# A change to a kernel

A Trainium2 kernel in raw Bass. Each change is traced through the code before it is run; then its result is given, and at the end why.

## The inputs

The reference program's inputs, by name, type and shape:

~~~text
L0_attn_x: float32 [4, 1024, 128]
L0_attn_w_q: float32 [128, 128]
L0_attn_w_k: float32 [128, 128]
L0_attn_w_v: float32 [128, 128]
L0_ffn_wg: float32 [128, 8]
L0_ffn_W: float32 [8, 128, 128]
L0_ffn_b: float32 [8, 128]
L1_attn_Wu: float32 [128, 128]
L1_attn_bu: float32 [128]
L1_attn_Wv: float32 [128, 128]
L1_attn_bv: float32 [128]
L1_attn_W1: float32 [64, 64]
L1_attn_b1: float32 [64]
L1_attn_W2: float32 [64, 64]
L1_attn_b2: float32 [64]
L1_attn_W3: float32 [64, 128]
L1_attn_b3: float32 [128]
L1_attn_Wo: float32 [128, 128]
L1_attn_bo: float32 [128]
L1_ffn_Wg: float32 [128, 8]
L1_ffn_W1: float32 [8, 128, 256]
L1_ffn_b1: float32 [8, 256]
L1_ffn_W2: float32 [8, 256, 128]
L1_ffn_b2: float32 [8, 128]
~~~

## The kernel

This version passes the check below. Parts that the changes do not touch are left out, as marked.

~~~python
from contextlib import ExitStack
import numpy as np
import concourse.bass as bass
from concourse import mybir
F32 = mybir.dt.float32
BF16 = mybir.dt.bfloat16
I32 = mybir.dt.int32
ALU = mybir.AluOpType
ACT = mybir.ActivationFunctionType
X = mybir.AxisListType.X
P = 128
D = 128
B, L = 4, 1024
T = B * L
NT = T // P
# ... lines 16 to 23 left out
HT = NT // 2
# ... lines 25 to 40 left out
def _const_columns():
    at = 0
    for name, n in (("ident", P), ("before", P), ("mask", P), ("rank", E), ("e_cap", E),
                    ("carry", E * NT), ("carry_half", E * HT), ("decay", J), ("minus_half", J), ("tile_no", TILES1H),
                    ("token", NT), ("token2", NT), ("token2b", NT)):
        CONST[name] = (at, at + n)
        at += n
    return at
# ... lines 49 to 141 left out
PAIRS1 = TILES1 // 2
# ... lines 143 to 146 left out
def projections_at(n):
    at = {1: [(0, 1)]}
    for b in range(1, B):
        at[J * b - 4] = [(b, 0)]
        at[J * b - 2] = [(b, 1)]
    return at.get(n, [])
# ... lines 153 to 156 left out
BV_AT, BU_AT, BO_AT = 0, D, 2 * D
NBIAS = 3 * D
PRELUDE = -3
VU_ORDER = (0, 1, 2, 3, 8, 9, 10, 11, 4, 5, 12, 13, 6, 7, 14, 15)
FORWARD_AT, INVERSE_AT, BACK_AT = (None, 4), (0, 8), (14, 21)
# ... lines 162 to 165 left out
SCATTER_IN_PRELUDE, SCATTER_PIECES = 12, 2
# ... lines 167 to 172 left out
def conv_at(r):
# ... lines 174 to 179 left out
    for h in range(HALF):
        at = INVERSE_AT[h]
        if at <= r < at + NC // 2:
            return [("inv", NC * h + 2 * (r - at) + u) for u in range(2)]
        k = r - BACK_AT[h]
        if 0 <= k <= 4:
            return ([("yt", 4 * h + k)] if k < 4 else []) + ([("wo", 4 * h + k - 1)] if k else [])
    return []
def two_layer_kernel(nc, x_in, cst_in, rope_in, fw_in, iv_in, pe_in, wqk_in, wvg_in, w0_in, b0_in,
                     fsmall_in, wv_in, wu_in, wg1_in, bvuo_in, wo_in,
                      w12_in, out):
    ctx = ExitStack()
    with ctx:
        def sb(name, shape, dt=F32):
            return ctx.enter_context(nc.sbuf_tensor(name, shape, dt))
        def ps(name, shape):
            return ctx.enter_context(nc.psum_tensor(name, shape, F32))
        def sem(name):
            return ctx.enter_context(nc.semaphore(name))
        slots0 = nc.dram_tensor("slots0", (SLOTS0, ROWW), F32, kind="Internal").ap()
        slots1 = nc.dram_tensor("slots1", (SLOTS1, ROWW), F32, kind="Internal").ap()
        moe0 = nc.dram_tensor("moe0", (T, D), F32, kind="Internal").ap()
        moe1 = nc.dram_tensor("moe1", (2 * T, D), F32, kind="Internal").ap()
        xres = sb("xres", [P, NT, D])
        row = sb("row", [P, NT, ROWW])
        xT = sb("xT", [P, T])
        cst = sb("cst", [P, NCONST])
        identb = sb("identb", [P, P], BF16)
        beforeb = sb("beforeb", [P, P], BF16)
        maskb = sb("maskb", [P, P], BF16)
        onesb = sb("onesb", [P, P], BF16)
        w0 = sb("w0", [P, E, D])
        bias = sb("bias", [P, NBIAS])
        biasb = sb("biasb", [P, NBIAS], BF16)
        pickb = sb("pickb", [P, P], BF16)
        w12 = sb("w12", [P, E, W_COLS])
        ring = sb("ring", [P, W_RING * W_COLS])
        wv = sb("wv", [P, D])
        wu = sb("wu", [P, D])
        wg1 = sb("wg1", [P, E])
        wo = sb("wo", [P, D])
        mats = sb("mats", [P, NC, 4, P])
        hspec = sb("hspec", [P, NC, 2, D])
        hspec0 = sb("hspec0", [P, 2, 2, D])
        pair_w = [ring[:, 2 * n * W_COLS:2 * (n + 1) * W_COLS].rearrange("p (n h) -> p n h", h=W_COLS) for n in range(RING_PAIRS)]
        stats = sb("stats", [P, NT, 6])
        mv = sb("mv", [P, NT, 2])
        rstd = sb("rstd", [P, NT])
        veps = sb("veps", [P, NT])
        nbias = veps
        xs = sb("xs", [P, UNROLL, ROWW])
# ... lines 231 to 240 stand in the diff
        m2 = sb("m2", [P, NT])
        best = sb("best", [P, NT])
        gate0 = sb("gate0", [P, NT])
        gate1 = sb("gate1", [P, NT])
        gate2 = sb("gate2", [P, NT])
        em2 = sb("em2", [P, NT])
        slot0 = sb("slot0", [P, NT], I32)
        slot1 = sb("slot1", [P, NT], I32)
        slot2 = sb("slot2", [P, NT], I32)
        cnt_i = sb("cnt_i", [P, E], I32)
        cnt_t = sb("cnt_t", [P, E], I32)
        ntile = sb("ntile", [P, E])
        ctile = sb("ctile", [P, E])
        base = sb("base", [P, E])
        ones8 = sb("ones8", [P, E])
        ecnt = sb("ecnt", [1, TILES1H])
        expert = sb("expert", [1, TILES1], I32)
        WORK = 17408
        work = sb("work", [P, WORK])
        place = [0]
        def part(n, shape=None, **kw):
            a = work[:, place[0]:place[0] + n]
            place[0] += n
            assert place[0] <= WORK
            return a.rearrange(shape, **kw) if shape else a
        rope = part(2 * L, "p (a m) -> p a m", a=2)
        wqk = part(4 * D, "p (a e) -> p a e", a=4)
        wvg = part(VGW)
        vsb = part(NT * D, "p (i d) -> p i d", d=D)
        negmax = part(NT)
        rsum = part(NT)
        rrec = part(NT)
        y0 = part(J * D, "p (j d) -> p j d", d=D)
        qk = [part(2 * L, "p (a m) -> p a m", a=2) for _ in range(2)]
        rtmp = part(2 * 512, "p (a m) -> p a m", a=2)
        prob = [part(L) for _ in range(2)]
        pT = [part(L, "p (j q) -> p j q", q=P) for _ in range(2)]
        hx, ht, hg, pe_sb = (w12[:, :, :].rearrange("p e h -> p (e h)")[:, n * L:(n + 1) * L] for n in range(4))
        y0_groups = [y0, *(ring[:, n * J * D:(n + 1) * J * D].rearrange("p (j d) -> p j d", d=D) for n in range(2)), y0]
        fw_small = ring[:, 0:2 * FO + D + 2]
        filt_v, filt_spec = ys, hspec
# ... lines 282 to 291 left out
        spec = [a.rearrange("p (c a w) -> p c a w", a=2, w=W) for a in (spec0, xT[:, :])]
        yT = spec0
        moe_back = [xT[:, n * 1024:(n + 1) * 1024].rearrange("p (i k d) -> p i k d", k=2, d=D) for n in range(NT // 8)]
# ... lines 295 to 305 left out
        S = [ps(f"psS{n}", [P, 2, 512]) for n in range(2)]
        TP = [ps(f"psT{n}", [P, 512]) for n in range(2)]
        O = [ps(f"psO{n}", [P, 512]) for n in range(2)]
        SB = [S[0][:, 0, :], S[0][:, 1, :], S[1][:, 0, :], S[1][:, 1, :]]
# ... lines 310 to 326 left out
        def over_e(a, n=NT):
            return a[:, 0:n].unsqueeze(1).to_broadcast([P, E, n])
        def over_i(name, n=NT):
            return col(name).unsqueeze(2).to_broadcast([P, E, n])
# ... lines 331 to 387 left out
        o_done = sem("o_done")
# ... lines 389 to 392 left out
        e_y = [sem(f"e_y{l}") for l in range(2)]
# ... lines 394 to 396 left out
        e_ha = sem("e_ha")
# ... lines 398 to 426 left out
        issued = sem("issued")
        T_USES, O_USES = [], []
        for n in range(NT):
            T_USES += [("p", n, c) for c in range((n % J + 4) // 4)]
            if n == FILT_RADIX_AT - 1:
                T_USES += [("h", 0), ("h", 1)]
            if n in (FILT_DFT_AT, FILT_DFT_AT + 1):
                T_USES += [("f", 2 * (n - FILT_DFT_AT) + u) for u in range(2)]
            if n:
                O_USES.append(("o", n - 1))
            T_USES += [("x", e) for e in expert0_at(n)]
            O_USES += [("y", e) for e in expert0_at(n - 1)]
            if gates_at(n):
                g = GATES_AT.index(n)
                T_USES += [("t", 2 * g), ("t", 2 * g + 1)]
                O_USES.append(("g", g))
            if n == COUNTS_AT:
                O_USES.append(("c", 1))
        O_USES.append(("o", NT - 1))
        T_AT = {use: u for u, use in enumerate(T_USES)}
        O_AT = {use: u for u, use in enumerate(O_USES)}
        SECOND = [n for n in range(NT) if n % J >= 4]
        def t_bank(*use):
            return TP[T_AT[use] % 2]
        def o_bank(*use):
            return O[O_AT[use] % 2]
        def pt_full_at(n, c):
            return sum(use[0] == "p" for use in T_USES[:T_AT[("p", n, c)] + 1])
        def wait_emptied(eng, uses, u):
            if u < 2:
                return
            kind, n, *c = uses[u - 2]
            if kind == "p":
                eng.wait_ge(*((pt_dve, SECOND.index(n) + 1) if c[0] else (pt_act, n + 1)))
            elif kind == "c":
                eng.wait_ge(rt, routing_step(n - 1, R1_CUM))
            else:
                if kind == "t":
                    n += 2 * B
                if kind == "h":
                    n = 4 * n + 3
                eng.wait_ge({"h": filt_v_done, "x": e_xT[0], "f": fs_free, "t": tr_free, "g": lg1_done, "o": o_done, "y": e_ys[0]}[kind], n + 1)
        C_USES = [use for r in range(PRELUDE, PAIRS1) for use in conv_at(r)]
        C_AT = {use: u for u, use in enumerate(C_USES)}
        def c_bank(*use):
            return SB[C_AT[use] % 4]
        def wait_c_emptied(eng, *use):
            if C_AT[use] < 4:
                return
            kind, n = C_USES[C_AT[use] - 4]
            if kind == "rc":
                eng.wait_ge(rt, routing_step(n - 1, R1_CUM))
            else:
                done = {"vu": uv_taken, "t": tr_free, "g": lg1_done, "fw": x_free, "inv": b_free, "yt": yt_free, "wo": wo_done}
                eng.wait_ge(done[kind], n + 1 + (2 * B if kind == "t" else 0))
        S_USES = [("pr", 0), ("pr", 1), ("s", 0)]
        for n in range(NT):
            for b, h in projections_at(n):
                S_USES += [("pr", 4 * b + 2 * h + u) for u in range(2)]
            if n + 1 < NT:
                S_USES.append(("s", n + 1))
            if n in FILT_AT:
                S_USES.append(("f", FILT_AT.index(n)))
        LAST_S, seen = {}, {}
        for use in S_USES:
# ... lines 492 to 497 stand in the diff
            tt, stt = eng.tensor_tensor, eng.scalar_tensor_tensor
            def did(ins):
                ins.then_inc(steps, 1)
                count[0] += 1
                return count[0]
            def after(step):
                eng.wait_ge(steps, step)
            p_, m_ = pm_[:, 0], pm_[:, 1]
            if count[0]:
                after(count[0])
            s1 = did(tt(p_, v[:, 0:4], v[:, 4:8], ALU.add))
            yield
            s2 = did(tt(m_, v[:, 0:4], v[:, 4:8], ALU.subtract))
            yield
            after(s1)
            did(tt(a[:, 1], p_[:, 0:2], p_[:, 2:4], ALU.subtract))
            yield
            s4 = did(tt(uv_[:, 0], p_[:, 0:2], p_[:, 2:4], ALU.add))
            yield
            after(s2)
            did(tt(uv_[:, 1, 0], m_[:, 1], m_[:, 3], ALU.subtract))
            yield
            s8 = did(tt(uv_[:, 1, 1], m_[:, 1], m_[:, 3], ALU.add))
            yield
            after(s4)
            did(tt(a[:, 0, 0], uv_[:, 0, 0], uv_[:, 0, 1], ALU.add))
            yield
            did(tt(a[:, 0, 1], uv_[:, 0, 0], uv_[:, 0, 1], ALU.subtract))
            yield
            s11 = did(stt(ej_[:, 0], m_[:, 2:4], RC, v[:, 0:2], ALU.mult, ALU.add))
            yield
            s12 = did(stt(ej_[:, 1], p_[:, 2:4], RC, v[:, 4:6], ALU.mult, ALU.add))
            yield
            after(s8)
            did(stt(a[:, 2], uv_[:, 1], RC, m_[:, 0:3:2], ALU.mult, ALU.add))
            yield
            s10 = did(stt(a[:, 3], uv_[:, 1], -RC, m_[:, 0:3:2], ALU.mult, ALU.add))
            yield
            after(s12)
            did(stt(v[:, 0:2], m_[:, 2:4], -RC, v[:, 0:2], ALU.mult, ALU.add))
            yield
# ... lines 539 to 562 left out
        def _(sp):
# ... lines 564 to 594 left out
            for n in range(TILES0):
# ... lines 596 to 598 left out
                if n == RING[0] - 1:
                    for a, b in [(w12[:, e, :], w12_in[e]) for e in range(E)] + [
                            (wv[:, :], wv_in), (wu[:, :], wu_in), (wg1[:, :], wg1_in), (wo[:, :], wo_in)]:
# ... lines 602 to 650 left out
        def _(pool):
# ... lines 652 to 675 left out
            def second_ids(h, g):
                at = slice(HT * h + 8 * g, HT * h + 8 * g + 8)
                pool.wait_ge(sent1[g], 16 * HT // 2 * (h + 1))
                pool.tensor_copy(ids[:, at], col("token2b").bitcast(I32)[:, at]).then_inc(ids_done, 1)
# ... lines 680 to 685 left out
            def send_back(l, n, dst, bound):
# ... lines 687 to 689 left out
                pool.indirect_dma_start(
                    dst[:, :], bass.IndirectOffsetOnAxis(ap=row_slots[l][m][:, D:ROWW].bitcast(I32), axis=0),
                    ys[:, n % UNROLL, :], None, bounds_check=bound, oob_is_err=False,
# ... lines 693 to 738 left out
            for p in range(PAIRS1):
                for n in (2 * p, 2 * p + 1):
                    send_back(1, n, moe1, 2 * T - 1)
                for j in range(SCATTER_PIECES):
                    at = SCATTER_IN_PRELUDE + SCATTER_PIECES * p + j
                    if at < 2 * HT:
                        dispatch_second(at)
        @block.scalar
        def _(act):
# ... lines 748 to 752 left out
            def take_transposes(k0):
                for u in range(2):
                    act.wait_ge(tr_full, k0 + u + 1)
                    act.activation(xT[:, 512 * ((k0 + u) % 8):512 * ((k0 + u) % 8) + 512], TP[u][:, :],
                                   ACT.Copy).then_inc(tr_free, 1)
            def take_values(g):
                take_transposes(2 * g)
                for u in range(4):
# ... lines 761 to 763 left out
                    pv = O[n % 2][:, 0:2 * VGW].rearrange("p (i w) -> p i w", w=VGW)
# ... lines 765 to 789 left out
            def filter_class0():
                act.wait_ge(fs_free, 4)
                for a in range(2):
                    act.activation(hspec0[:, a, :, :], hspec[:, 0, a, :].unsqueeze(1).to_broadcast([P, 2, D]),
# ... lines 794 to 797 left out
            def split_bias(k):
# ... lines 799 to 801 left out
                act.activation(biasb[PARTS[k], :], bias[PARTS[k], :], ACT.Copy).then_inc(split_done, 1)
# ... lines 803 to 823 left out
            def take_transposed(u, bank):
                act.wait_ge(tr_full, 2 * B + u + 1)
                act.activation(xT[:, 512 * u:512 * u + 512], bank[:, :], ACT.Copy).then_inc(tr_free, 1)
# ... lines 827 to 846 left out
            for n in range(NT):
# ... lines 848 to 858 left out
                    for u in range(2):
                        filter_spectrum(2 * (n - FILT_DFT_AT) + u)
                if n == FILT_DFT_AT + 2:
                    filter_class0()
                if 0 <= n - SPLIT_AT < 2 * len(PARTS) and (n - SPLIT_AT) % 2 == 0:
                    split_bias((n - SPLIT_AT) // 2)
                for g, part in NORM_AT.get(n, []):
                    norm_rows(g, part)
                if gates_at(n):
                    g = GATES_AT.index(n)
                    for u in (2 * g, 2 * g + 1):
                        take_transposed(u, t_bank("t", u))
                    take_gates(g, o_bank("g", g))
                if n == COUNTS_AT - 1:
                    routing_exp(0)
                if n == COUNTS_AT:
                    second_exp(0)
                for e in expert0_at(n):
                    act.wait_ge(e_t[0], e + 1)
                    if e >= 2:
                        act.wait_ge(e_y[0], e - 1)
                    act.activation(xsT0[e % 2], t_bank("x", e)[:, :], ACT.Copy).then_inc(e_xT[0], 1)
            def take_projection(u):
                act.wait_ge(uvg_full, u + 1)
                if u == 8:
                    act.wait_ge(y0_used, NT)
                unit = VU_ORDER[u]
                q = unit % 8
                b, j = divmod(4 * q, J)
                o = vv[b // 2][:, j:j + 4, (b % 2) * D:(b % 2 + 1) * D] if unit < 8 else uu[:, 4 * q:4 * q + 4, :]
                act.activation(o, c_bank("vu", u).rearrange("p (t d) -> p t d", d=D), ACT.Copy).then_inc(uv_taken, 1)
            def take_inverse(v):
                act.wait_ge(b_full, v + 1)
                act.activation(spec[v // NC][:, v % NC, :, :].rearrange("p a w -> p (a w)"),
                               c_bank("inv", v), ACT.Copy).then_inc(b_free, 1)
            def take_y(q):
                act.wait_ge(yt_full, q + 1)
                act.activation(yT[:, 512 * q:512 * q + 512], c_bank("yt", q), ACT.Copy).then_inc(yt_free, 1)
            def take_rows(p):
                act.wait_ge(e_t[1], p + 1)
                if p >= 2:
                    act.wait_ge(e_h, p - 1)
# ... lines 901 to 915 stand in the diff
                        take_projection(k)
                    if kind == "t":
                        take_transposed(k, c_bank("t", k))
                    if kind == "g":
                        take_gates(k, c_bank("g", k))
                        routing_exp(1)
                    if kind == "rc":
                        second_exp(1)
                    if kind == "inv":
# ... lines 925 to 934 stand in the diff
                    i = HT + 4 * m + t
                    last = act.activation(moe_back[m][:, t, 1, :], moe_back[m][:, t, 1, :], ACT.Copy,
                                          scale=gate2[:, i:i + 1])
                last.then_inc(gated2, 1)
        @block.tensor
        def _(pe):
            def mm(o, lhsT, rhs, start=True, stop=True):
                return pe.matmul(o, lhsT, rhs, start=start, stop=stop)
            def keep_running(bank, n):
                for _ in range(n):
                    mm(bank[:, :].rearrange("p (t q) -> p t q", q=P), identb[:, :],
                       beforeb[:, :].unsqueeze(1).to_broadcast([P, 4, P]))
            def transpose_tokens(k):
                for u in range(2):
                    n = 2 * k + u
                    if n >= 2:
                        pe.wait_ge(tr_free, n - 1)
                    for q in range(4):
                        i = 4 * (n % 8) + q
                        pe.wait_ge(xn_done, NT * (k // B) + i + 1)
                        last = pe.transpose(TP[u][:, q * P:(q + 1) * P], row[:, i, 0:D], ident)
                    last.then_inc(tr_full, 1)
            def values_and_gates(g):
                for u in range(4):
                    n = 4 * g + u
                    pe.wait_ge(tr_free, 2 * g + u // 2 + 1)
                    if n >= 2:
                        pe.wait_ge(vg_free, n - 1)
                    for q in range(2):
                        i = 2 * n + q
                        last = mm(O[n % 2][:, q * VGW:(q + 1) * VGW], xT[:, i * P:(i + 1) * P], wvg)
                    last.then_inc(vg_full, 1)
            def routing_counts(k, bank):
                half = k - 1 if k else None
                pe.wait_ge(rt, routing_step(half, R1_OH) if k else R0_OH)
                n = E * (HT if k else NT)
                mm(bank[:, 0:n], beforeb[:, :], one_hots(half))
                mm(bank[:, n:2 * n], onesb[:, :], one_hots(half)).then_inc(rt_mm, 1)
            def filter_layer(k):
                if k == 1:
                    wait_scores_bank(("f", k))
                    keep_running(S[0][:, 0, :], WARM_FILTER)
                if k:
                    pe.wait_ge(f_dve, 2 * k)
                if k < 2:
                    wait_scores_bank(("f", k))
                    for h in range(2):
                        r = (pe_sb[0:FO, :], hg[0:FO, :])[k][:, 512 * h:512 * h + 512]
                        last = mm(S[0][0:FO, h, :], (f1w, f2w)[k], r)
                else:
                    pe.wait_ge(twos_done, 1)
                    for j in range(J):
                        if j % 4 == 0:
                            wait_emptied(pe, T_USES, T_AT[("h", j // 4)])
                        last = mm(t_bank("h", j // 4)[:, (j % 4) * P:(j % 4) * P + P], hg[0:FO + 1, j * P:(j + 1) * P], f3w)
                last.then_inc(f_full, 1)
            def dft(o, a, c, s):
                for n in range(2):
                    mm(o[n], mats[:, c, 2 * n, :], a[:, 0, :], stop=False)
                    last = mm(o[n], mats[:, c, 2 * n + 1, :], a[:, 1, :], start=False)
# ... lines 995 to 1002 left out
            def project(b, h):
                for u in (2 * h, 2 * h + 1):
# ... lines 1005 to 1007 left out
                    for a in range(2):
                        last = mm(slot[:, a, :], wqk[:, 2 * (u % 2) + a, :],
                                  xT[:, b * L + 512 * (u // 2):b * L + 512 * (u // 2) + 512])
                    last.then_inc(pr_full, 1)
            def scores(n):
# ... lines 1013 to 1017 left out
                for c in range((i + 4) // 4):
                    w = min(512, (i + 1) * P - 512 * c)
                    diagonal = c == i // 4
                    last = mm(S[n % 2][:, c, 0:w], q, qk[b % 2][:, 1, 512 * c:512 * c + w], stop=not diagonal)
                    if diagonal:
                        last = mm(S[n % 2][:, c, w - P:w], identb[:, :], maskb[:, :], start=False)
                last.then_inc(s_full, 1)
            def wait_scores_bank(use):
                before = LAST_S[use]
                if before is not None:
                    kind, n = before
                    pe.wait_ge(*{"pr": (rope_mul, 2 * n + 2), "s": (exp_done, n + 1), "f": (f_act, 3 * n + 1)}[kind])
# ... lines 1030 to 1041 left out
            def weigh_values(n):
# ... lines 1043 to 1045 left out
                for j in range(i + 1):
                    if j == 4:
                        pe.wait_ge(pt_dve, SECOND.index(n) + 1)
                    last = mm(o_bank("o", n)[:, 0:D], pT[n % 2][:, j, :], vsb[:, b * J + j, :], start=j == 0, stop=j == i)
# ... lines 1050 to 1055 left out
            def gates(g, bank):
                pe.wait_ge(l1_w_loaded, 16 * N_L1W)
                for i in range(J * g, J * g + J):
                    pe.wait_ge(tr_free, 2 * B + i // 4 + 1)
                    last = mm(bank[:, (i % J) * E:(i % J) * E + E], xT[:, i * P:(i + 1) * P], wg1[:, :])
# ... lines 1061 to 1068 left out
            def expert0_out(e):
# ... lines 1070 to 1072 left out
                for t in range(GROUP):
                    last = mm(o_bank("y", e)[:, t * D:(t + 1) * D], xsT0[e % 2][:, t * P:(t + 1) * P], w0[:, e, :])
                last.then_inc(e_y[0], 1)
# ... lines 1076 to 1079 left out
                values_and_gates(g)
                if g == 1:
                    pe.wait_ge(rope_loaded, 32)
                    project(0, 0)
            pe.wait_ge(casts_done, 3)
            pe.wait_ge(ones_done, 2)
            scores(0)
            pe.wait_ge(vg_free, 16)
            keep_running(O[0], WARM_COUNTS)
            routing_counts(0, O[0])
            pe.wait_ge(filt_loaded, 32)
            for n in range(NT):
                for b, h in projections_at(n):
                    project(b, h)
                if n + 1 < NT:
                    scores(n + 1)
                if n in FILT_AT:
                    filter_layer(FILT_AT.index(n))
                transpose_probs(n)
                if n == FILT_RADIX_AT - 1:
                    filter_layer(2)
                if n in (FILT_DFT_AT, FILT_DFT_AT + 1):
                    for u in range(2):
                        filter_spectrum(2 * (n - FILT_DFT_AT) + u)
                if n == 1:
                    pe.wait_ge(rt, R0_CUM)
                if n:
                    weigh_values(n - 1)
                for e in expert0_at(n):
                    expert0_rows(e)
                for e in expert0_at(n - 1):
                    expert0_out(e)
                if gates_at(n):
                    g = GATES_AT.index(n)
                    for u in (2 * g, 2 * g + 1):
                        wait_emptied(pe, T_USES, T_AT[("t", u)])
                        transpose_norms(u, t_bank("t", u))
                    wait_emptied(pe, O_USES, O_AT[("g", g)])
                    if g == 0:
                        keep_running(o_bank("g", g), WARM_GATES)
                    gates(g, o_bank("g", g))
                if n == COUNTS_AT:
# ... lines 1122 to 1136 stand in the diff
            pe.wait_ge(pick_done, 4)
            def forward(u):
                if u % NC == 0:
                    pe.wait_ge(rad, RAD_F * (u // NC + 1))
                pe.wait_ge(*((mats_loaded[u % NC], 32) if u >= NC else (fw_loaded, 16)))
                wait_c_emptied(pe, "fw", u)
                o = c_bank("fw", u)
                dft([o[:, 0:W], o[:, W:2 * W]], spec[u // NC][:, u % NC, :, :], u % NC, x_full)
            def inverse(v):
                hf, c = divmod(v, NC)
                pe.wait_ge(y_ready, v + 1)
                pe.wait_ge(mats_loaded[c], (16, 48)[hf])
                wait_c_emptied(pe, "inv", v)
                o = c_bank("inv", v)
                dft([o[:, 0:W], o[:, W:2 * W]], spec[hf][:, c, :, :], c, b_full)
            def transpose_y(q):
                if q % 4 == 0:
                    pe.wait_ge(conv_done, 2 * (q // 4) + 2)
                wait_c_emptied(pe, "yt", q)
                for t in range(4):
                    b, j = divmod(4 * q + t, J)
                    last = pe.transpose(c_bank("yt", q)[:, t * P:(t + 1) * P],
                                        vv[b // 2][:, j, (b % 2) * D:(b % 2 + 1) * D], ident)
                last.then_inc(yt_full, 1)
# ... lines 1161 to 1171 stand in the diff
                    pe.wait_ge(e_xT[1], p)
                for t in range(2):
                    n = 2 * p + t
                    pe.wait_ge(xs_loaded[n % RING[1]], turn(1, n))
                    last = pe.transpose(TP[0][:, t * P:(t + 1) * P], row_slots[1][n % RING[1]][:, 0:D], ident)
# ... lines 1177 to 1188 stand in the diff
                if p >= 2:
                    pe.wait_ge(e_ys[1], p - 1)
                else:
                    pe.wait_ge(o_done, NT)
# ... lines 1193 to 1205 stand in the diff
                    if kind == "t":
                        wait_c_emptied(pe, "t", k)
                        transpose_norms(k, c_bank("t", k))
                    if kind == "g":
                        wait_c_emptied(pe, "g", k)
                        gates(k, c_bank("g", k))
                    if kind == "rc":
                        wait_c_emptied(pe, "rc", k)
                        keep_running(c_bank("rc", k), WARM_COUNTS_2)
                        routing_counts(k, c_bank("rc", k))
                    if kind == "fw":
                        forward(k)
                    if kind == "inv":
                        inverse(k)
                    if kind == "yt":
# ... lines 1221 to 1230 stand in the diff
            def norm_stats(k):
                g = k % B
                if k < B:
                    dve.wait_ge(x_loaded[g], 16)
                for i in range(J * g, J * g + J):
                    dve.bn_stats(stats[:, i, :], xres[:, i, :]).then_inc(stats_done, 1)
                dve.wait_ge(stats_done, J * (k + 1))
                for i in range(J * g, J * g + J):
                    dve.bn_aggr(mv[:, i, :], stats[:, i, :]).then_inc(aggr_done, 1)
            def norm_rows(k, a=0, n=J):
                g = k % B
                dve.wait_ge(rstd_done, J * k + a + n)
                for i in range(J * g + a, J * g + a + n):
                    ts(row[:, i, 0:D], xres[:, i, :], mv[:, i, 0:1], rstd[:, i:i + 1], ALU.subtract,
                       ALU.mult).then_inc(xn_done, 1)
            def filter_cubic(k):
                dve.wait_ge(f_act, 3 * k + 2)
                stt(ht[0:FO, :], ht[0:FO, :], 1.0, hx[0:FO, :], ALU.add, ALU.mult).then_inc(f_dve, 1)
            def filter_gelu(k):
                dve.wait_ge(f_act, 3 * k + 3)
                stt(hg[0:FO, :], hg[0:FO, :], 1.0, hx[0:FO, :], ALU.add, ALU.mult).then_inc(f_dve, 1)
            n_rt = [0]
            def rstep(ins):
                ins.then_inc(rt, 1)
                n_rt[0] += 1
                yield
                dve.wait_ge(rt, n_rt[0])
            def best_expert(half, n):
                src, rel, score = logits(half), table(REL, half), table(SCORE, half)
                yield from rstep(dve.tensor_reduce(m1[:, 0:n], ei(src), X, ALU.max))
                yield from rstep(tt(rel[:, :, :], src[:, :, :], over_e(m1, n), ALU.subtract))
                yield from rstep(stt(score[:, :, :], rel[:, :, :], 0.0, over_i("rank", n), ALU.is_ge, ALU.mult))
                yield from rstep(dve.tensor_reduce(best[:, 0:n], ei(score), X, ALU.max))
                yield from rstep(tt(table(OH1, half)[:, :, :], score[:, :, :], over_e(best, n), ALU.is_equal))
            def inverse_sum(half, n, gate):
                yield from rstep(dve.tensor_reduce(best[:, 0:n], ei(table(EXPL, half)), X, ALU.add))
                yield from rstep(dve.reciprocal(gate, best[:, 0:n]))
            def earlier_tokens(k, half, n, bank):
                cum, score = flat(table(CUM, half)), flat(table(SCORE, half))
                dve.wait_ge(rt_mm, k + 1)
                before, total = bank[:, 0:E * n], bank[:, E * n:2 * E * n]
                yield from rstep(dve.tensor_tensor_scan(cum, col("carry_half" if k else "carry"), total, 0.0, ALU.mult, ALU.add))
                yield from rstep(tt(score, cum, total, ALU.subtract))
                yield from rstep(tt(score, score, before, ALU.add))
            def routing0():
# ... lines 1276 to 1281 left out
                yield from earlier_tokens(0, None, NT, O[0])
# ... lines 1283 to 1288 left out
            def routing1(h, bank):
                rel, score, oh1, oh2 = table(REL, h), table(SCORE, h), table(OH1, h), table(OH2, h)
                at = slice(HT * h, HT * h + HT)
# ... lines 1292 to 1304 left out
                yield from inverse_sum(h, HT, gate1[:, at])
                yield from rstep(tt(gate2[:, at], em2[:, 0:HT], gate1[:, at], ALU.mult))
# ... lines 1307 to 1314 left out
                yield from rstep(stt(score[:, :, :], base[:, :].unsqueeze(2).to_broadcast([P, E, HT]), float(P), score[:, :, :],
                                     ALU.mult, ALU.add))
                for o, onehot, m in ((slot1, oh1, m1), (slot2, oh2, m2)):
                    yield from rstep(tt(flat(rel), flat(score), flat(onehot), ALU.mult))
                    yield from rstep(dve.tensor_reduce(m[:, 0:HT], ei(rel), X, ALU.add))
                    dve.tensor_copy(o[:, at], m[:, 0:HT]).then_inc(slot1_ready, 1)
                yield from rstep(tt(ecmp[:, :, :], ctile[0:1, :].unsqueeze(1).to_broadcast([1, TILES1H, E]),
                                    cst[0:1, CONST["tile_no"][0]:CONST["tile_no"][1]].unsqueeze(2).to_broadcast([1, TILES1H, E]), ALU.is_le))
# ... lines 1323 to 1408 left out
            dve.memset(pickb[:, :], 0.0).then_inc(pick_done, 1)
            dve.wait_ge(pick_done, 1)
            for r in (0, 32, 64):
                dve.memset(pickb[r:r + 1, :], 1.0).then_inc(pick_done, 1)
# ... lines 1413 to 1453 left out
            def attention_row(n):
                dve.wait_ge(o_full, n + 1)
                dve.wait_ge(rrec_done, n + 1)
                stt(xres[:, n, :], o_bank("o", n)[:, 0:D], rrec[:, n:n + 1], xres[:, n, :], ALU.mult,
                    ALU.add).then_inc(o_done, 1)
            def expert0_bias(e):
# ... lines 1460 to 1462 left out
                dve.wait_ge(e_y[0], e + 1)
                tt(ys[:, GROUP * (e % 2):GROUP * (e % 2 + 1), :], o_bank("y", e)[:, :].rearrange("p (t d) -> p t d", d=D),
                   y0[:, e, :].unsqueeze(1).to_broadcast([P, GROUP, D]), ALU.add).then_inc(e_ys[0], 1)
            def add_experts(i):
                g, j = divmod(i, J)
                dve.wait_ge(y0_loaded[g], 16)
                dve.wait_ge(o_done, i + 1)
# ... lines 1470 to 1490 left out
            for n in range(NT):
# ... lines 1492 to 1512 left out
                if 0 <= n - SPLIT_AT < 2 * len(PARTS) - 1 and (n - SPLIT_AT) % 2:
                    k = (n - SPLIT_AT + 1) // 2
                    dve.wait_ge(split_done, k)
                    tt(bias[PARTS[k], :], bias[PARTS[k], :], biasb[PARTS[k], :], ALU.subtract).then_inc(split_sub, 1)
# ... lines 1517 to 1528 left out
            def product(u):
# ... lines 1530 to 1534 left out
                for a in range(2):
                    shape, x_ = ([P, 2, 2, D], "p (a b d) -> p a b d") if c == 0 else ([P, 4, D], "p (a d) -> p a d")
                    kw = dict(a=2, d=D) if c == 0 else dict(d=D)
                    h_ = hspec0[:, a, :, :].unsqueeze(2) if c == 0 else hspec[:, c, a, :].unsqueeze(1)
                    o_ = t_[a].rearrange("p a w -> p (a w)").rearrange(x_, **kw)
                    tt(o_, c_bank("fw", u).rearrange(x_, **kw), h_.to_broadcast(shape), ALU.mult).then_inc((pmul, x_free)[a], 1)
                dve.wait_ge(pmul, u + 1)
                dve.wait_ge(x_free, u + 1)
                y = spec[hf][:, c]
                tt(y[:, 0], t_[0][:, 0], t_[1][:, 1], ALU.subtract)
                tt(y[:, 1], t_[0][:, 1], t_[1][:, 0], ALU.add).then_inc(y_ready, 1)
            def radix_back(hf):
                dve.wait_ge(y_ready, NC * (hf + 1))
                dve.wait_ge(b_free, NC * (hf + 1))
                yield from radix_inverse(spec[hf], vv[hf])
                for b in range(2 * hf, 2 * hf + 2):
                    v_ = vv[hf][:, :, (b % 2) * D:(b % 2 + 1) * D]
                    tt(v_, v_, uu[:, J * b:J * b + J, :], ALU.mult).then_inc(conv_done, 1)
                    yield
            def first_sums():
                for b in range(2):
                    dve.wait_ge(back_a_loaded[b], 16)
                    dve.wait_ge(wo_done, 4)
                    for k, gate in enumerate((gate1, gate2)):
                        if k:
                            dve.wait_ge(sums_a, 2 * J * b + J)
                        for j in range(J):
                            i = J * b + j
                            stt(xres[:, i, :], moe_back_a[b][:, j, k, :], gate[:, i:i + 1], xres[:, i, :], ALU.mult,
                                ALU.add).then_inc(sums_a, 1)
                            yield
            def radix_passes():
                dve.wait_ge(uv_taken, 4)
                yield from radix_forward(dve, rad, n_rad, vv[0], spec[0], pm, ej, uv)
                dve.wait_ge(uv_taken, 16)
                yield from radix_forward(dve, rad, n_rad, vv[1], spec[1], pm, ej, uv)
                for hf in range(HALF):
                    yield from radix_back(hf)
            def add_y(q):
                dve.wait_ge(wo_full, q + 1)
                r_ = xres[:, 4 * q:4 * q + 4, :]
                tt(r_, c_bank("wo", q).rearrange("p (t d) -> p t d", d=D), r_, ALU.add).then_inc(wo_done, 1)
            def expert1_out(p):
                m = 2 * p % UNROLL
                for n in (2 * p, 2 * p + 1):
# ... lines 1580 to 1586 stand in the diff
            take(passes, RADIX_FIRST)
            take(second_routing, R1_OH)
            take(passes, RAD_F - RADIX_FIRST)
            finish(second_routing)
            dve.wait_ge(hspec_done, 4)
            for c in range(NC):
                product(c)
# ... lines 1594 to 1605 stand in the diff
            assert next(passes, None) is None
            finish(sums)
            for m in range(NT // 8):
                dve.wait_ge(back_loaded[m], 16)
                q = NT // 8 + m
                r_ = xres[:, 4 * q:4 * q + 4, :]
                for t in range(4):
                    i = 4 * q + t
                    last = stt(xres[:, i, :], moe_back[m][:, t, 0, :], gate1[:, i:i + 1], xres[:, i, :], ALU.mult, ALU.add)
                last.then_inc(out_a, 1)
                dve.wait_ge(out_a, m + 1)
                dve.wait_ge(gated2, m + 1)
                tt(r_, r_, moe_back[m][:, :, 1, :], ALU.add).then_inc(out_ready, 1)
def kernel(**inputs):
    import concourse.bacc as bacc
    from concourse.bass_utils import run_bass_kernel_spmd
    a = {k: np.asarray(v) for k, v in inputs.items()}
    fw, iv = dft_matrices()
    wq, wk = a["L0_attn_w_q"], a["L0_attn_w_k"]
    swap = np.arange(D) ^ 1
    args = {
        "x": a["L0_attn_x"],
        "cst": constants(),
        "rope": rope_tables(),
        "fw": fw,
        "iv": iv,
        "pe": position_table(),
        "wqk": np.concatenate([wq.T, wq[swap].T, wk.T, wk[swap].T], 1),
        "wvg": np.concatenate([a["L0_attn_w_v"].T, a["L0_ffn_wg"]], 1),
        "w0": a["L0_ffn_W"].transpose(2, 0, 1),
        "b0": a["L0_ffn_b"],
        "fsmall": np.concatenate([
            np.pad(np.concatenate([a["L1_attn_W1"], a["L1_attn_W2"]], 1), ((0, 1), (0, 0))),
            np.concatenate([a["L1_attn_W3"], a["L1_attn_b3"][None]], 0),
            np.pad(np.stack([a["L1_attn_b1"], a["L1_attn_b2"]], 1), ((0, 1), (0, 0)))], 1),
        "wv": a["L1_attn_Wv"],
        "wu": a["L1_attn_Wu"],
        "wg1": a["L1_ffn_Wg"],
        "bvuo": np.concatenate([a["L1_attn_bv"], a["L1_attn_bu"], a["L1_attn_bo"]]),
        "wo": a["L1_attn_Wo"],
        "w12": np.concatenate([
            a["L1_ffn_W1"],
# ... lines 1648 to 1653 left out
    for name, v in args.items():
        v = np.ascontiguousarray(v)
        arrays[f"in_{name}"] = v
        aps.append(nc.dram_tensor(f"in_{name}", v.shape, mybir.dt.from_np(v.dtype), kind="ExternalInput").ap())
    aps.append(nc.dram_tensor("out", (B, L, D), F32, kind="ExternalOutput").ap())
    two_layer_kernel(nc, *aps)
    return run_bass_kernel_spmd(nc, [arrays], core_ids=[0]).results[0]["out"]
~~~

## The check

Each version is built for the chip and then run in the instruction-level simulator with its race detector on. The run must end, and the outputs must be finite and agree with the reference within bounds. A version can fail by a data race, a semaphore race, a deadlock, NaN or inf, wrong values, a read of memory that it has not written, or a refusal by the build. The simulator fills memory that was never written with NaN and refuses most reads of bytes that still belong to an earlier tile.

## Change 1, to the kernel above

~~~diff
--- before.py
+++ after.py
@@ -231,10 +231,10 @@
         ys = sb("ys", [P, UNROLL, D])
         xsT = sb("xsT", [P, 2, 2 * P])
         tables = sb("tables", [P, 6, E, NT])
-        hT = sb("hT", [P, 4, P])
+        hT = sb("hT", [P, 2, 4, P])
         late = sb("late", [P, GROUP * P])
         ecmp = late[0:1, 0:TILES1H * E].rearrange("p (n e) -> p n e", e=E)
-        xsT0 = [hT[:, :, :].rearrange("p f q -> p (f q)"), late[:, :]]
+        xsT0 = [hT[:, 0, :, :].rearrange("p f q -> p (f q)"), late[:, :]]
         lg = sb("lg", [P, E, NT])
         ohb = sb("ohb", [P, E, NT], BF16)
         m1 = sb("m1", [P, NT])
@@ -492,6 +492,10 @@
             slot = {"s": use[1] % 2, "pr": (use[1] + 1) % 2, "f": 0}[use[0]]
             LAST_S[use] = seen.get(slot)
             seen[slot] = use
+        def hidden_bank(p):
+            return (TP[1], O[1])[p % 2]
+        def out_bank(p):
+            return O[0][:, 2 * D * (p % 2):2 * D * (p % 2 + 1)]
         def wait_sent_back(eng, l, n):
             eng.wait_ge(sent_back[n % RING[l]], turn(l, n))
         def radix_forward(eng, steps, count, v, a, pm_, ej_, uv_):
@@ -901,15 +905,18 @@
                 act.activation(xsT[:, p % 2, :], TP[0][:, 0:2 * P], ACT.Copy).then_inc(e_xT[1], 1)
             def hidden(p):
                 act.wait_ge(e_h, p + 1)
-                if p:
-                    act.wait_ge(e_y[1], p)
+                if p >= 2:
+                    act.wait_ge(e_y[1], p - 1)
                 for k in range(4):
-                    last = act.activation(hT[:, k, :], TP[1][:, k * P:(k + 1) * P], ACT.Relu,
+                    last = act.activation(hT[:, p % 2, k, :], hidden_bank(p)[:, k * P:(k + 1) * P], ACT.Relu,
                                           bias=pair_w[p % RING_PAIRS][:, k // 2, B1_AT + k % 2:B1_AT + k % 2 + 1])
                 last.then_inc(e_ha, 1)
             act.wait_ge(y0_used, (B - 1) * J)
             for r in range(PRELUDE, PAIRS1):
+                if 0 <= r + 1 < PAIRS1:
+                    hidden(r + 1)
                 if 0 <= r + 2 < PAIRS1:
+                    take_rows(r + 2)
                     copy_weights(r + 2)
                 for kind, k in conv_at(r):
                     if kind == "vu":
@@ -925,10 +932,6 @@
                         take_inverse(k)
                     if kind == "yt":
                         take_y(k)
-                if 0 <= r + 1 < PAIRS1:
-                    hidden(r + 1)
-                if 0 <= r + 2 < PAIRS1:
-                    take_rows(r + 2)
             for m in range(NT // 8):
                 act.wait_ge(back_loaded[m], 16)
                 for t in range(4):
@@ -1122,15 +1125,17 @@
                     wait_emptied(pe, O_USES, O_AT[("c", 1)])
                     routing_counts(1, o_bank("c", 1))
             weigh_values(NT - 1)
+            def bias_of_four_tiles(o, at):
+                mm(o.rearrange("p (t d) -> p t d", d=D), pickb[0:96, :],
+                   biasb[0:96, at:at + D].unsqueeze(1).to_broadcast([96, 4, D]), stop=False)
             def project_vu(u):
                 wait_c_emptied(pe, "vu", u)
                 unit = VU_ORDER[u]
                 o = c_bank("vu", u)
+                bias_of_four_tiles(o, (BV_AT, BU_AT)[unit // 8])
                 for t in range(4):
                     i = 4 * (unit % 8) + t
-                    mm(o[:, t * D:(t + 1) * D], pickb[0:96, :], biasb[0:96, (BV_AT, BU_AT)[unit // 8]:(BV_AT, BU_AT)[unit // 8] + D],
-                       stop=False)
-                    last = mm(o[:, t * D:(t + 1) * D], xT[:, i * P:(i + 1) * P], (wv, wu)[unit // 8][:, :], start=False)
+                    last = mm(o[:, t * D:(t + 1) * D], xT[:, i * P:(i + 1) * P], (wv, wu)[unit // 8][:, :], start=False, stop=t == 3)
                 last.then_inc(uvg_full, 1)
             pe.wait_ge(exp_done, NT)
             pe.wait_ge(split_done, len(PARTS))
@@ -1161,11 +1166,11 @@
             def project_y(q):
                 pe.wait_ge(yt_free, q + 1)
                 wait_c_emptied(pe, "wo", q)
+                bias_of_four_tiles(c_bank("wo", q), BO_AT)
                 for t in range(4):
                     i = 4 * q + t
                     o = c_bank("wo", q)[:, t * D:(t + 1) * D]
-                    mm(o, pickb[0:96, :], biasb[0:96, BO_AT:BO_AT + D], stop=False)
-                    last = mm(o, yT[:, i * P:(i + 1) * P], wo[:, :], start=False)
+                    last = mm(o, yT[:, i * P:(i + 1) * P], wo[:, :], start=False, stop=t == 3)
                 last.then_inc(wo_full, 1)
             def expert_rows(p):
                 if p:
@@ -1177,12 +1182,14 @@
                 last.then_inc(e_t[1], 1)
             def expert_hidden(p):
                 pe.wait_ge(e_xT[1], p + 1)
-                if p:
-                    pe.wait_ge(e_ha, p)
+                if p >= 2:
+                    pe.wait_ge(e_ha, p - 1)
+                else:
+                    pe.wait_ge(o_done, NT)
                 pe.wait_ge(e_w, 2 * p + 2)
                 for t in range(2):
                     for f in range(2):
-                        last = mm(TP[1][:, (2 * t + f) * P:(2 * t + f + 1) * P],
+                        last = mm(hidden_bank(p)[:, (2 * t + f) * P:(2 * t + f + 1) * P],
                                   pair_w[p % RING_PAIRS][:, t, f * P:(f + 1) * P], xsT[:, p % 2, t * P:(t + 1) * P])
                 last.then_inc(e_h, 1)
             def expert_out(p):
@@ -1193,13 +1200,15 @@
                 pe.wait_ge(e_ha, p + 1)
                 for t in range(2):
                     we = pair_w[p % RING_PAIRS][:, t, W2_AT:B2_AT]
-                    o = O[p % 2][:, t * D:(t + 1) * D]
-                    mm(o, hT[:, 2 * t, :], we[:, 0:D], stop=False)
-                    last = mm(o, hT[:, 2 * t + 1, :], we[:, D:2 * D], start=False)
+                    o = out_bank(p)[:, t * D:(t + 1) * D]
+                    mm(o, hT[:, p % 2, 2 * t, :], we[:, 0:D], stop=False)
+                    last = mm(o, hT[:, p % 2, 2 * t + 1, :], we[:, D:2 * D], start=False)
                 last.then_inc(e_y[1], 1)
             for r in range(PRELUDE, PAIRS1):
-                if 0 <= r:
-                    expert_out(r)
+                if 0 <= r + 1 < PAIRS1:
+                    expert_hidden(r + 1)
+                if 0 <= r + 2 < PAIRS1:
+                    expert_rows(r + 2)
                 for kind, k in conv_at(r):
                     if kind == "vu":
                         project_vu(k)
@@ -1221,10 +1230,8 @@
                         transpose_y(k)
                     if kind == "wo":
                         project_y(k)
-                if 0 <= r + 1 < PAIRS1:
-                    expert_hidden(r + 1)
-                if 0 <= r + 2 < PAIRS1:
-                    expert_rows(r + 2)
+                if 0 <= r:
+                    expert_out(r)
         @block.vector
         def _(dve):
             tt, stt, ts = dve.tensor_tensor, dve.scalar_tensor_tensor, dve.tensor_scalar
@@ -1580,7 +1587,7 @@
                     if n >= UNROLL:
                         wait_sent_back(dve, 1, n - UNROLL)
                 dve.wait_ge(e_y[1], p + 1)
-                tt(ys[:, m:m + 2, :], O[p % 2][:, 0:2 * D].rearrange("p (t d) -> p t d", d=D),
+                tt(ys[:, m:m + 2, :], out_bank(p).rearrange("p (t d) -> p t d", d=D),
                    pair_w[p % RING_PAIRS][:, :, B2_AT:W_COLS], ALU.add).then_inc(e_ys[1], 1)
             passes, sums = radix_passes(), first_sums()
             second_routing = routing1(1, c_bank("rc", 2))
@@ -1594,12 +1601,12 @@
             for r in range(PAIRS1):
                 pieces = RADIX_AT.get(r, 0)
                 take(passes, pieces // 2)
-                expert1_out(r)
                 for kind, k in conv_at(r):
                     if kind == "fw":
                         product(k)
                     if kind == "wo":
                         add_y(k)
+                expert1_out(r)
                 take(passes, pieces - pieces // 2)
                 if r >= SUM_AT:
                     take(sums, SUM_PIECES)
~~~

### Trace

1. The hunks.
- `hT` grows from [P,4,P] to [P,2,4,P]; `xsT0[0]` is slot 0.
- New `hidden_bank(p)` = TP[1] or O[1]; new `out_bank(p)` = columns 0:256 (even p) or 256:512 (odd p) of O[0].
- ACT `hidden`: waits `e_y[1] >= p-1`, writes `hT[:, p%2]`, reads `hidden_bank(p)`. `hidden(r+1)` and `take_rows(r+2)` move to the head of the round.
- PE `project_vu`, `project_y`: one bias matmul over 512 columns, then four `start=False` matmuls.
- PE `expert_hidden`: waits `e_ha >= p-1`, else `o_done >= NT`; writes `hidden_bank(p)`.
- PE `expert_out`: writes `out_bank(p)`, reads `hT[:, p%2]`; moves to the end of the round, hidden and rows to the head.
- DVE `expert1_out`: reads `out_bank(p)`; moves after the conv work.

2. Banks. `O = [ps(f"psO{n}", [P, 512]) ...]` in F32 is 512 x 4 = 2048 bytes a partition, one bank. D = 128, so `out_bank(0)` is O[0][:, 0:256] and `out_bank(1)` is O[0][:, 256:512]. Both halves span all 128 partitions of the same bank. Before the change, `O[p % 2]` put neighbouring pairs in different banks.

3. Writer and reader of O[0]. PE `expert_out(p)` waits `pe.wait_ge(e_ys[1], p - 1)` for p >= 2, else `o_done >= NT`, then `pe.wait_ge(e_ha, p + 1)`; its last matmul increments `e_y[1]`. DVE `expert1_out(p)` waits `e_y[1] >= p + 1`, reads `out_bank(p)` with `tt`, and increments `e_ys[1]`. After the read of pair p, `e_ys[1]` = p+1.
- p=0: PE writes columns 0:256; `e_y[1]` = 1; DVE may read 0:256.
- p=1: PE waits `o_done >= 32` and `e_ha >= 2`, then writes 256:512. Neither names the DVE read of pair 0.
- p=2: waits `e_ys[1] >= 1`, the read of pair 0. The read of pair 1 (value 2) is not awaited.
- p=10: waits `e_ys[1] >= 9`, reads of pairs 0 to 8; pair 9 is open.
- Last p: the same, pair p-1 is open.
The same bytes are protected, since pair p-2 is the previous user of the half. The other half of the bank is not.

4. Does another wait order the DVE read of pair p-1 before PE `expert_out(p)`? Take p=1, PE round r=1: `expert_hidden(2)` (`e_xT[1] >= 3`, `e_ha >= 1`, `e_w >= 6`), `expert_rows(3)`, conv items, `expert_out(1)`.
- `e_ha >= 2` comes from ACT `hidden(1)` in ACT round 0, which waits only `e_h >= 2`. No DVE link.
- `e_xT[1] >= 3` comes from `take_rows(2)`, ACT round 0, waiting `e_t[1] >= 3`, `e_h >= 1`. No DVE link.
- `expert_rows(3)` waits `e_xT[1] >= 3` and `xs_loaded`; a ring refill could follow a send-back, but a row for pair 3 being gated on pair 0's output depends on RING[1], which is left out.
- `e_w >= 6` comes from `copy_weights(2)`, body left out. ACT issues it in round 0, ahead of that round's conv work; a ring reuse wait would name pair 2 - RING_PAIRS. With RING_PAIRS = 2 that would be pair 0. In general, `expert_out(p)` follows `expert_hidden(p+1)`, whose weight slot was freed by the DVE read of pair p+1-RING_PAIRS; `expert1_out` does read `pair_w` for the B2 bias.

5. How large is RING_PAIRS? `fw_small` and `y0_groups` view `ring` up to 2*J*D = 2048 columns (J = 8, from L/P). `w12` is [P,E,W_COLS] and holds four views of L = 1024, so E*W_COLS >= 4096; with E = 8 (`ones8` is [P,E]), W_COLS >= 512, and the printed layout of 256 W1 columns, two B1, 256 W2 and 128 B2 gives about 642. That bound does not exclude 2 pairs. The old order settles more: ACT ran `copy_weights(r+2)` at the head of round r, while PE began round r with `expert_out(r)`, which needs only `hidden(r)` from ACT round r-1. With 2 pairs the copy would wait for `expert1_out(r)`, which was possible there. In the new order with 2 pairs: ACT `copy_weights(r+2)` waits for DVE `expert1_out(r)`, which waits for PE `expert_out(r)` at the end of PE round r, after conv items. Those items wait, through `wait_c_emptied`, on evacuations four uses back: at r=0 `inv` 0, 1 are taken after the copy, but PE round 0 waits only on earlier uses. No cycle is forced. The value and the copy's waits are left out, so the printed lines give no ordering here; with 3 or more pairs the link reaches only pair p-2.

6. Conv waits on DVE. `inverse(v)` at r=1 waits `y_ready >= 3, 4`, from `product(c)` before the DVE loop. `wait_c_emptied` at r=1 names uses four back, from the prelude or round 0. DVE round r-1 now runs `product`/`add_y` before `expert1_out(r-1)`, so PE round r waiting on those results does not cover the read that follows them. No printed line orders the pair.

7. Consequence. The Trainium skill, "PSUM — Partial Sum Buffer", states that a TensorE write and a VectorE read on one bank and quadrant collide even at disjoint columns, and that guarding must be by bank, not address. The PE write of O[0][:, 256:512] and the DVE read of O[0][:, 0:256] are such a pair, unordered by any printed wait at p=1.

8. Accumulation in O[0]. `start=True` for t=1 clears the bits of the bank, but the t=0 group has finished its two matmuls in PE order; data stays. The other half keeps its values. Numerically sound.

9. `hidden_bank`. `expert_hidden(p)` waits `e_ha >= p-1`: `hidden(p-2)`, last reader of the same bank, is done. For p=1, O[1]: `o_done >= 32` covers the last `attention_row`; earlier DVE reads precede it in the FIFO, and the preceding O[1] uses were chained by `wait_emptied`. For p=0, TP[1] was used this way before, now with an extra wait. `o_done` reaches 32 from the last `attention_row`, after `weigh_values(NT - 1)`, which PE issues earlier, so no cycle.

10. `hT`. `hidden(p)` waits `e_y[1] >= p-1`, meaning `expert_out(p-2)` has read slot p%2. `expert_out(p)` waits `e_ha >= p+1`. Slot 1 is first written by `hidden(1)` before `expert_out(1)` reads it. Growth is 2048 bytes a partition; the total cannot be formed from the printed constants.

11. Bias matmul. Output [128,4,128] is 512 fp32, one bank; the broadcast moving operand [96,4,128] is bf16 in SBUF with a zero step inside the partition, stationary `pickb[0:96]`. `start=True` sets the bits on all 512 columns; each of the four then adds its own 128. Sum per tile is bias plus product. `stop` has no effect on the bits.

12. Ordering for deadlock. PE round r: `expert_hidden(r+1)` needs `take_rows(r+1)` and `copy_weights(r+1)` from ACT round r-1. ACT round r: `hidden(r+1)` needs PE's head of round r and `e_y[1] >= r`, from the end of PE round r-1; `take_rows(r+2)` needs `expert_rows(r+2)`. `expert_out(r)` needs `hidden(r)`, ACT round r-1, and DVE round r-2. DVE round r conv work needs PE round r. All printed edges point backward or within a round in order.

13. Forecast. The bias merge, `hT` and `hidden_bank` close on their waits. The shared bank O[0] stays open: `e_ys[1] >= p - 1` leaves the DVE read of pair p-1 unordered against the PE write of pair p in the same bank. It is first met at p=1. The expected failure is a PSUM bank conflict; the left-out weight-ring wait is one route that might order it.

Verdict before the run: it fails with a data race (chance of passing: 17 in 100).

### Result

The version failed with a data race.

~~~text
PsumBankConflict: PSUM bank conflict (core 0): PE WRITE(psO0) and the earlier DVE READ(psO0) both use PSUM bank 6, partitions 0-31, and nothing orders them: the earlier instruction is DVE instruction #574 and engine PE is only synchronized with DVE instructions through #568.
Prior Instruction I-7112 : DVE TensorTensor wait:S[e_y1]>=1 out=[dt.float32@ys_set:[[1024, 128], [1, 256]]] in=[dt.float32@psO0_set:[[512, 128], [1, 256]], dt.float32@ring_set+514:[[3852, 128], [642, 2], [1, 128]]] op=AluOpType.add  update:S[e_ys1]++1
Current Instruction I-5063 :  PE Matmult wait:S[e_ha]>=2 out=[dt.float32@psO0_set+256:[[512, 128], [1, 128]]] in=[dt.float32@ring_set+1542:[[3852, 128], [1, 128]], dt.float32@hT_set+512:[[1024, 128], [1, 128]]] start_tensor_calc=True stop_tensor_calc=False tile_size=(128, 128) tile_position=(0, 0) 
~~~

## Trying a fix

Steps 3 and 7 found it: PE's write at psO0+256 is pair 1 in `expert_out`; DVE instruction #574 reads pair 0's half, while PE is synchronized only through #568. A repair that keeps the shared bank can await every earlier read of it: `e_ys[1] >= p`. All eight banks are occupied.

~~~diff
--- before.py
+++ after.py
@@ -1194,6 +1194,6 @@
                 last.then_inc(e_h, 1)
             def expert_out(p):
-                if p >= 2:
-                    pe.wait_ge(e_ys[1], p - 1)
+                if p:
+                    pe.wait_ge(e_ys[1], p)
                 else:
                     pe.wait_ge(o_done, NT)
~~~

The new wait puts pair p-1's DVE read before pair p's PE write. `expert1_out(p - 1)` needs only `expert_out(p - 1)` from the previous PE round, so the printed lines close no cycle. Conv work for round p is already issued before the wait. Remaining risks are the left-out `RADIX_AT`, `copy_weights` and DMA waits, and a later fault in the reordered rounds or the bias merge of `project_y`, hidden by this early stop. Chance of passing: 85 in 100.

The patched version passed the check.

The pass confirms that awaiting pair p-1's read closes the conflict, with no deadlock; the patched version was not run on a chip. It cures the fault and gives up the overlap of that DVE read with pair p's PE write. One forecast phrase is too narrow: "needs only `expert_out(p - 1)` from the previous PE round". `product` and `add_y` now precede that read and need conv results. `RADIX_AT` and the `copy_weights` waits were left out.

## Why change 1 failed

The rule comes from the Trainium skill, "PSUM — Partial Sum Buffer": two engines collide on one bank and quadrant even at disjoint columns. Before the change, `O[p % 2]` put neighbouring pairs in different banks, so a wait that reached only pair p-2 named the last reader of the bank.

On a chip the harm comes whenever the two accesses overlap: that page reports status 1004 and wrong reads (not run).

The trace in hindsight. Step 3 decided it, with the rule in step 7; both hold.

Steps 4 and 5 rested on left-out lines (`RING[1]`, `copy_weights`, `RING_PAIRS`), and step 5 inferred J, E and the weight layout. The message settles the doubts that bear on the race, though it says nothing of J or E. The `ring` row is 3852 = 6 x 642, so `W_COLS` is 642 and there are three pairs; the weight link reaches only pair p-2. Neither the row refill nor the weight copy ordered the pair. The trace named no second fault, and the patched version keeps the bias merge, `hT`, `hidden_bank` and the shared bank of `out_bank` unchanged.

To carry over. When a change folds two alternating PSUM buffers into column halves of one bank, check that the PE write is ordered against every access of another engine to the same bank and quadrants, not only to the same columns. A wait on the previous reader of the same half is not enough.
